# A change to a kernel

A Trainium2 kernel in raw Bass. Each change is traced through the code before it is run; then its result is given, and at the end why.

## The inputs

The reference program's inputs, by name, type and shape:

~~~text
x: float32 [1, 1024, 128]
ctx_1024: float32 [1, 6404, 128]
L0_attn_W_in: float32 [512, 128]
L0_attn_W_conv: float32 [256, 1, 4]
L0_attn_W_xproj: float32 [40, 256]
L0_attn_W_dt: float32 [256, 8]
L0_attn_b_dt: float32 [256]
L0_attn_A_log: float32 [256, 16]
L0_attn_D: float32 [256]
L0_attn_W_out: float32 [128, 256]
L0_xattn_w_q: float32 [128, 128]
L0_xattn_w_kv: float32 [128, 16]
L0_xattn_w_concat: float32 [128, 128]
L0_ffn_sW1: float32 [1, 128, 512]
L0_ffn_sb1: float32 [1, 512]
L0_ffn_sW2: float32 [1, 512, 128]
L0_ffn_sb2: float32 [1, 128]
L0_ffn_rW1: float32 [15, 128, 256]
L0_ffn_rb1: float32 [15, 256]
L0_ffn_rW2: float32 [15, 256, 128]
L0_ffn_rb2: float32 [15, 128]
L0_ffn_gW: float32 [128, 15]
L0_ffn_gb: float32 [15]
L1_attn_w_qkv: float32 [128, 384]
L1_attn_b_qkv: float32 [384]
L1_attn_a_q: float32 [8, 16]
L1_attn_b_q: float32 [16, 8]
L1_attn_a_v: float32 [8, 16]
L1_attn_b_v: float32 [16, 8]
L1_attn_w_proj: float32 [128, 128]
L1_attn_b_proj: float32 [128]
L1_xattn_Wk: float32 [128, 128]
L1_xattn_Wv: float32 [128, 128]
L1_xattn_bv: float32 [128]
L1_xattn_Wq: float32 [128, 128]
L1_xattn_bq: float32 [128]
L1_xattn_Wo: float32 [128, 128]
L1_xattn_bo: float32 [128]
L1_ffn_Wg: float32 [8, 128]
L1_ffn_W1: float32 [8, 256, 128]
L1_ffn_b1: float32 [8, 256]
L1_ffn_W2: float32 [8, 256, 128]
L1_ffn_b2: float32 [8, 256]
L1_ffn_W3: float32 [8, 128, 256]
L1_ffn_b3: float32 [8, 128]
~~~

## The kernel

This version passes the check below. Parts that the changes do not touch are left out, as marked.

~~~python
from contextlib import ExitStack
import concourse.bass as bass
from concourse import mybir
F32 = mybir.dt.float32
BF16 = mybir.dt.bfloat16
F32R = mybir.dt.float32r
ALU = mybir.AluOpType
ACT = mybir.ActivationFunctionType
AX = mybir.AxisListType
P = 128
D = 128
T = 1024
NT = T // P
HALF = 512
H = 16
HD = D // H
# ... lines 17 to 27 left out
        self.eng, self.sem, self.n = eng, sem, 0
# ... lines 29 to 34 left out
        self.nc, self.dram, self.ctx = nc, dram, ctx
        self.norms = 0
    def sb(self, name, shape, dt=F32, ctx=None):
        return (ctx or self.ctx).enter_context(self.nc.sbuf_tensor("sb_" + name, shape, dt))
    def ps(self, name, shape, ctx, dt=F32):
        return ctx.enter_context(self.nc.psum_tensor("ps_" + name, shape, dt))
    def sem(self, name):
        return self.ctx.enter_context(self.nc.semaphore(name))
# ... lines 43 to 47 left out
    k.x_tok = k.sb("x_tok", [P, NT, D])
    k.x_T = k.sb("x_T", [P, T])
    k.ident = k.sb("ident", [P, P])
# ... lines 51 to 64 left out
        def _(pool):
            nc.gpsimd.memset(k.ident[:], 0.0).then_inc(k.ident_zeroed, 1)
            pool.wait_ge(k.ident_zeroed, 1)
            nc.gpsimd.affine_select(out=k.ident[:], in_=k.ident[:], compare_op=ALU.not_equal, fill=1.0, base=0,
                                    pattern=[[-1, P]], channel_multiplier=1).then_inc(k.ident_ready, 1)
        @block.vector
        def _(dve):
            nc.vector.memset(k.ones_b[:], 1.0)
            dve.wait_ge(k.ident_ready, 1)
            nc.vector.tensor_reduce(k.half_sel_q[:], k.ident[:].rearrange("p (g w c) -> p g w c", w=2, c=2 * HD)[:, :, 1, :],
                                    AX.XY, ALU.add, negate=True)
            nc.vector.tensor_reduce(k.half_sel[:], k.ident[:].rearrange("p (g w c) -> p g w c", w=2, c=HD)[:, :, 1, :],
                                    AX.XY, ALU.add, negate=True).then_inc(k.sel_step, 1)
            nc.vector.memset(k.shift_one[:], 0.0).then_inc(k.sel_step, 1)
            dve.wait_ge(k.sel_step, 2)
            for lo in (TERMS, P // 2 + TERMS):
                nc.vector.memset(k.half_sel[lo:lo + 32, :], 1.0)
                nc.vector.memset(k.shift_one[lo:lo + 32, :], 1.0)
            nc.vector.tensor_scalar(k.minus_low[:], k.ident[:], k.half_sel_q[:], None, ALU.mult)
            nc.vector.tensor_copy(k.ident_b[:], k.ident[:]).then_inc(k.consts_ready, 1)
def residual_norm(k, tag, branch, added=False, store=None, turned=None):
    nc = k.nc
    with ExitStack() as tmp:
# ... lines 88 to 93 left out
        turned = k.ps(tag + "_turned", [P, T], tmp) if turned is None else turned
# ... lines 95 to 97 left out
        with nc.Block() as block:
# ... lines 99 to 118 left out
            def _(act):
                nc.scalar.preload_act_table(ACT.Sqrt)
                act.wait_ge(k.var_ready, n + 1)
                nc.scalar.activation(sd[:], var[:], ACT.Sqrt).then_inc(k.sd_ready, 1)
                if store is None:
                    for h in range(2):
                        act.wait_ge(k.turned_ready, 2 * n + h + 1)
                        nc.scalar.copy(k.x_T[:, h * HALF:(h + 1) * HALF], turned[:, h * HALF:(h + 1) * HALF])
            @block.tensor
            def _(pe):
                if store is None:
                    for t in range(NT):
                        pe.wait_ge(k.tile_ready, NT * n + t + 1)
                        ins = nc.tensor.transpose(turned[:, t * P:(t + 1) * P], k.x_tok[:, t, :], k.ident[:])
                        if t % 4 == 3:
                            ins.then_inc(k.turned_ready, 1)
            @block.sync
            def _(sp):
                if store is not None:
                    for h in range(2):
                        sp.wait_ge(k.tile_ready, NT * n + 4 * h + 4)
                        sp.dma_start(store[:, 4 * h:4 * h + 4, :], k.x_tok[:, 4 * h:4 * h + 4, :]).then_inc(stored, 16)
                    sp.wait_ge(stored, 32)
# ... lines 142 to 174 left out
        d, sem = k.dram, self.loaded
# ... lines 176 to 255 left out
        self.k.nc.scalar.activation(self.columns(r), self.bank(r), ACT.Identity, bias=self.k.shift_one[:]).then_inc(self.k_high, 1)
# ... lines 257 to 268 left out
def mamba(k):
    nc, d = k.nc, k.dram
    DI, NS, DR, KC = 2 * D, 16, D // 16, 4
    ROWS = DR + 2 * NS
    LOADS = 6
    GROUPS, SLOTS = 2, NS // 2
    DEPTH = 3
    ctx = ExitStack()
    with ctx:
# ... lines 278 to 315 left out
        gated, out_ready = k.sem("y_gated"), k.sem("mamba_out_ready")
# ... lines 317 to 323 left out
        out_ps = wide(2).rearrange("p (t e) -> p t e", t=NT)
# ... lines 325 to 334 left out
        def add_read(pe, n, s):
# ... lines 336 to 339 left out
            for h in range(2):
                ins = nc.tensor.matmul(half(y[s], h), k.ident[:], read[:, s, h * HALF:(h + 1) * HALF], start=False, stop=True,
                                       skip_group_check=True)
# ... lines 343 to 349 left out
        with nc.Block() as block:
            @block.sync
            def _(sp):
# ... lines 353 to 370 left out
                for i, made in ((0, dbc_high), (1, dbc_low)):
                    sp.wait_ge(made, 1)
                    for g in range(GROUPS):
                        first = DR + g * SLOTS
                        sp.dma_start(b_rows[32 * g + i:32 * g + i + 1, :, :].bitcast(F32), dbc_half[i][first:first + SLOTS, :].bitcast(F32)).then_inc(b_moved, 16)
# ... lines 376 to 385 left out
            def _(pool):
                keys.replicate(pool, w_kv)
                nc.gpsimd.memset(ones[:].bitcast(F32), 1.0).then_inc(keys.rep_ready, 1)
                keys.replicate_queries(pool)
                for n in range(NS):
                    c_is_loaded(pool, n)
                    for s in range(2):
                        if n == NS - 1 and s == 1:
                            break
                        pool.wait_ge(scanned, 2 * n + s + 1)
                        if n > 0:
                            pool.wait_ge(y_added, 2 * (n - 1) + s + 1)
                        nc.gpsimd.tensor_tensor(read[:, s, :], state[:, s, :], c_all[:, n % DEPTH, :], ALU.mult).then_inc(read_ready, 1)
            @block.tensor
            def _(pe):
# ... lines 401 to 435 left out
                for s in range(2):
                    for h in range(2):
                        nc.tensor.matmul(half(y[s], h), diag[:, s, :], xc[:, s, h * HALF:(h + 1) * HALF], start=True, stop=True,
                                         skip_group_check=True)
# ... lines 440 to 452 left out
                pe.wait_ge(gated, 2)
# ... lines 454 to 459 left out
            def _(act):
                act.wait_ge(in_loaded, 32)
                keys.load(act, 1)
                act.dma_start(k.x_tok[:], d["x"].rearrange("b (t p) d -> p (b t) d", p=P)).then_inc(k.x_loaded, 16)
                link = Chain(act, act_step)
                for s in range(2):
                    act.wait_ge(xz_ready, s + 1)
                    nc.scalar.copy(xpad[:, s, PAD:PAD + T], xz[s]).then_inc(xpad_ready, 1)
# ... lines 468 to 479 left out
                nc.scalar.copy(dbc_half[0], dbc).then_inc(dbc_high, 1)
# ... lines 481 to 485 left out
                for s in range(2):
                    nc.scalar.activation(soft[:, s, :], soft[:, s, :], ACT.Ln, bias=1.0).then_inc(log_ready, 1)
# ... lines 488 to 498 left out
            def _(dve):
# ... lines 500 to 534 left out
                for n in range(NS):
                    for s in range(2):
                        if n == 0:
                            dve.wait_ge(log_ready, s + 1)
                            dve.wait_ge(keys.k_done, keys.LATE)
                            nc.vector.tensor_tensor(delta[:, s, :], delta[:, s, :], soft[:, s, :], ALU.add).then_inc(delta_ready, 1)
# ... lines 541 to 543 left out
                        nc.vector.tensor_tensor(drive[s], drive[s], u[:, s, :], ALU.mult).then_inc(driven, 1)
# ... lines 545 to 548 left out
                        nc.vector.tensor_tensor_scan(state[:, s, :], decay[:, s, :], drive[s], 0.0, ALU.mult, ALU.add).then_inc(scanned, 1)
# ... lines 550 to 552 left out
                nc.vector.tensor_tensor(read[:, 1, :], state[:, 1, :], c_all[:, (NS - 1) % DEPTH, :], ALU.mult).then_inc(last_read, 1)
                for r in range(keys.LATE, keys.LATE + 3):
                    keys.halve(dve, r)
                for s in range(2):
                    dve.wait_ge(y_added, 2 * NS - 1 + s)
                    nc.vector.tensor_tensor(read[:, s, :], y[s], zs[:, s, :], ALU.mult).then_inc(gated, 1)
# ... lines 559 to 561 left out
def context_attention(k):
# ... lines 563 to 573 left out
    ctx = ExitStack()
    with ctx:
# ... lines 576 to 578 left out
        with ExitStack() as tmp:
# ... lines 580 to 630 left out
            def rows(blk):
# ... lines 632 to 667 left out
            def take_shift(eng, copy, blk, half):
# ... lines 669 to 671 left out
                copy(q_stack[lo:lo + 2, blk // 2, cols], bank((blk, half))[0:2, :]).then_inc(shift_ready[half], 1)
# ... lines 673 to 685 left out
            def subtract_high(pe, i):
                pe.wait_ge(q_high, i + 1)
                nc.tensor.matmul(q_bank(i), k.minus_low[:], q_rows(i), start=False, stop=True,
                                 skip_group_check=True).then_inc(q_minus, 1)
            def copy_queries(act, i, ready, done):
                act.wait_ge(ready, i + 1)
                nc.scalar.copy(q_rows(i), q_bank(i).rearrange("p (t c) -> p t c", t=4)).then_inc(done, 1)
# ... lines 693 to 701 left out
            def take_values(act):
                act.wait_ge(v_ready, 1)
                nc.scalar.copy(k.val_ones[:, 0:NCH - 1, 0:HD], v_ps[:, 0:NCH - 1, :])
                nc.scalar.copy(k.val_ones[0:TAIL, NCH - 1, 0:HD], v_ps[0:TAIL, NCH - 1, :]).then_inc(v_taken, 1)
# ... lines 706 to 777 left out
            def take_acc(act, blk):
                act.wait_ge(pv_done, (blk + 1) * NCH)
                nc.scalar.copy(gathered[:, blk, :], acc_ps[:, 0:QUART]).then_inc(acc_used, 1)
# ... lines 781 to 815 left out
            with nc.Block() as block:
                @block.tensor
                def _(pe):
# ... lines 819 to 851 left out
                def _(act):
# ... lines 853 to 857 left out
                    for u in range(TILES):
# ... lines 859 to 866 left out
                        if u == FIRST_TURN:
                            take_shift(act, nc.scalar.copy, 0, "A")
                    for i in held_jobs[0:2]:
                        copy_job(act, i, job_bank(i))
                    take_shift(act, nc.scalar.copy, 0, "B")
# ... lines 872 to 877 left out
                def _(pool):
                    nc.gpsimd.memset(q_first[HALF_P:P, :].bitcast(F32), 0.0)
                    for h in range(HB):
                        pool.wait_ge(q_done, h + 1)
                        nc.gpsimd.tensor_copy(q_first[0:HALF_P, h * P:(h + 1) * P],
                                              q_stack[0:HALF_P, 0, h * P:(h + 1) * P].bitcast(F32)).then_inc(first_ready, 1)
                @block.vector
                def _(dve):
                    link = k.chain(dve)
                    for blk in range(NB):
                        for u in range(TILES):
                            maximum(dve, blk, u)
                            if u == TILES // 2 - 1:
                                negate(dve, link, blk, "A")
                        negate(dve, link, blk, "B")
        with ExitStack() as tmp:
            merged = k.sb("merged", [P, NT, D], F32, tmp)
            k.out_ps = k.ps("xattn0_out_ps", [P, NT, D], tmp)
            finish_heads(k, "xattn0", gathered, merged, w_out, k.out_ps, by_tile=True)
            residual_norm(k, "norm1", k.out_ps)
    k.layer0.close()
def finish_heads(k, tag, gathered, merged, w_out, out_ps, by_tile):
    nc = k.nc
    with ExitStack() as tmp:
        turn_ps = k.ps(tag + "_turn_ps", [P, 4, 4, P], tmp)
        recip = k.sb(tag + "_recip", [P, 4, 4, 4], F32, tmp)
        turned, used, recip_ready = k.sem(tag + "_turned"), k.sem(tag + "_turn_used"), k.sem(tag + "_recip")
        projection = Projection(k, tag, merged, w_out, out_ps, tmp)
        per_m = gathered.shape[2] // P
        M = gathered.shape[1]
        GROUPS = M * per_m // 4
        with nc.Block() as block:
            @block.tensor
            def _(pe):
                for g in range(GROUPS):
                    if g >= 4:
                        pe.wait_ge(used, g - 3)
                    for i in range(4):
                        w = g * 4 + i
                        m, s = w // per_m, w % per_m
                        ins = nc.tensor.transpose(turn_ps[:, g % 4, i, :], gathered[:, m, s * P:(s + 1) * P], k.ident[:])
                    ins.then_inc(turned, 1)
                    if by_tile and g >= 2:
                        pe.wait_ge(used, g - 1)
                        projection.turn(pe, g - 2)
                pe.wait_ge(used, GROUPS)
                for t in range(NT - 2 if by_tile else 0, NT):
                    projection.turn(pe, t)
                projection.multiply(pe)
            @block.scalar
            def _(act):
                projection.copy(act)
            @block.vector
            def _(dve):
                for g in range(GROUPS):
                    dve.wait_ge(turned, g + 1)
                    rows = turn_ps[:, g % 4, :, :].rearrange("p i (q r) -> p i q r", q=4)
                    nc.vector.reciprocal(recip[:, g % 4, :, :], rows[:, :, :, HD]).then_inc(recip_ready, 1)
                    dve.wait_ge(recip_ready, g + 1)
                    for i in range(4):
                        src = turn_ps[:, g % 4, i, :].rearrange("p (q r) -> p q r", q=4)[:, :, 0:HD]
# ... lines 939 to 944 left out
                        ins = nc.vector.tensor_tensor(dst, src, recip[:, g % 4, i, :].unsqueeze(2).to_broadcast([P, 4, HD]),
                                                      ALU.mult)
                    ins.then_inc(used, 1)
class Projection:
    def __init__(self, k, tag, merged, w_out, out_ps, ctx):
        self.k, self.merged, self.w_out, self.out_ps = k, merged, w_out, out_ps
        self.back_ps = k.ps(tag + "_back_ps", [P, T], ctx)
        self.merged_T = k.sb(tag + "_merged_T", [P, T], F32, ctx)
        self.back, self.back_copied = k.sem(tag + "_back"), k.sem(tag + "_back_copied")
    def turn(self, pe, t):
        ins = self.k.nc.tensor.transpose(self.back_ps[:, t * P:(t + 1) * P], self.merged[:, t, :], self.k.ident[:])
        if t % 4 == 3:
            ins.then_inc(self.back, 1)
    def copy(self, act):
        for h in range(2):
            act.wait_ge(self.back, h + 1)
            self.k.nc.scalar.copy(self.merged_T[:, h * HALF:(h + 1) * HALF],
                                  self.back_ps[:, h * HALF:(h + 1) * HALF]).then_inc(self.back_copied, 1)
    def multiply(self, pe):
        for t in range(NT):
            if t % 4 == 0:
                pe.wait_ge(self.back_copied, t // 4 + 1)
            self.k.nc.tensor.matmul(self.out_ps[:, t, :], self.merged_T[:, t * P:(t + 1) * P], self.w_out[:],
                                    start=True, stop=True)
def choose(nc, link, values, width, pads, n_top, lowest, top8, wanted, left, chosen):
    mark = 2.0 * lowest
    for t in range(NT):
        ins = nc.vector.max(top8[:, t, :], values[:, t, :])
    link(ins)
    link(nc.vector.tensor_copy(wanted[:, :, 0:n_top], top8[:, :, 0:n_top]))
    for t in range(NT):
        ins = nc.vector.match_replace(left[:, t, :], wanted[:, t, :], values[:, t, :], mark)
    link(ins)
    link(nc.vector.tensor_scalar(chosen, left[:, :, 0:width], mark, None, ALU.is_equal))
def experts0(k):
# ... lines 980 to 985 stand in the diff
    with ctx:
# ... lines 987 to 1002 stand in the diff
        total = k.sb("e0_total", [P, NT], F32, ctx)
        top8 = k.sb("e0_top8", [P, NT, 8], F32, ctx)
        wanted = k.sb("e0_wanted", [P, NT, 8], F32, ctx)
        left = k.sb("e0_left", [P, NT, E + PADS], F32, ctx)
# ... lines 1007 to 1069 stand in the diff
                ins.then_inc(logits_ready, 1)
# ... lines 1071 to 1082 stand in the diff
                nc.scalar.preload_act_table(ACT.Gelu)
            def copy_gates(act):
                act.wait_ge(turned, 1)
                nc.scalar.copy(gates_T[:], turn_ps).then_inc(turn_copied, 1)
            def choose_gates(dve):
                link = k.chain(dve)
                def spread(x, n):
# ... lines 1090 to 1096 stand in the diff
                link(nc.vector.tensor_reduce(top[:], logits[:], AX.X, ALU.max))
                nc.vector.tensor_tensor(logits[:], logits[:], spread(top, E), ALU.subtract).then_inc(shifted, 1)
                dve.wait_ge(exp_ready, 1)
                link(nc.vector.tensor_reduce(total[:], weights[:, :, 0:E], AX.X, ALU.add))
# ... lines 1101 to 1158 stand in the diff
    nc = k.nc
    LORA = 32.0 / Params.RANK
    HALF_P = P // 2
    NB = H
    QUART = T // 4
    NRANGE = 2
    TILES = NT * NRANGE
    EXPS = 2 * NT
    PLACES = 4
    BUFS = 4
    ctx = ExitStack()
    with ctx:
        q_stack = k.sb("s_q_stack", [P, H // 2, T], F32R, ctx)
        key_stack = k.sb("s_key_stack", [P, H // 2, T], F32R, ctx)
        val = k.sb("s_val_ones", [P, NT, H, 32], F32, ctx)
        gathered = k.sb("s_gathered", [P, H, QUART], F32, ctx)
        w_proj, b_proj = k.params.s_w_proj, k.params.s_b_proj
        with ExitStack() as tmp:
            w, b_feat = k.params.s_w, k.params.s_b_feat
            lora_a, lora_b = k.params.s_lora_a, k.params.s_lora_b
            mask = k.sb("s_mask", [P, H, HD], F32, tmp)
            mix = k.sb("s_mix", [P, 2, D], F32, tmp)
# ... lines 1181 to 1186 left out
            banks = k.ps("s_ps", [P, 8, HALF], tmp)
# ... lines 1188 to 1207 left out
            def product(x):
                kind, half = divmod(x % 4, 2)
                return kind, x // 4, slice(half * HALF, (half + 1) * HALF)
            def stack_of(x):
                kind, pair, cols = product(x)
                return (q_stack if kind else key_stack)[:, pair, cols]
            def make_stack(pe, x):
                if x >= len(MADE_IN):
                    pe.wait_ge(halved, x - len(MADE_IN) + 1)
                kind, pair, cols = product(x)
                nc.tensor.matmul(banks[:, MADE_IN[x % 4], :], rep[:, kind, pair, :], plain[:, 1 - kind, cols], start=True,
                                 stop=True).then_inc(made, 1)
            def high_half(act, x):
                act.wait_ge(made, x + 1)
                if product(x)[0]:
                    ins = nc.scalar.copy(stack_of(x), banks[:, MADE_IN[x % 4], :])
                else:
                    ins = nc.scalar.activation(stack_of(x), banks[:, MADE_IN[x % 4], :], ACT.Identity, bias=k.shift_one[:])
                ins.then_inc(high, 1)
            def halve(dve, x):
                dve.wait_ge(high, x + 1)
                nc.vector.scalar_tensor_tensor(out=stack_of(x), in0=stack_of(x).bitcast(F32),
                                               scalar=(k.half_sel_q if product(x)[0] else k.half_sel)[:],
                                               in1=banks[:, MADE_IN[x % 4], :], op0=ALU.mult, op1=ALU.add).then_inc(halved, 1)
            def head(blk):
                return blk // 2 + H // 2 * (blk % 2)
            def rows(blk):
# ... lines 1235 to 1240 left out
            for b in range(NB):
                now = [[] for _ in range(EXPS)]
# ... lines 1243 to 1261 left out
            def max_tile(pe, blk, u):
                t, r = divmod(u, NRANGE)
                nc.tensor.matmul(bank((blk, u)), q_stack[rows(blk), blk // 2, t * P:(t + 1) * P],
                                 key_stack[rows(blk), blk // 2, r * HALF:(r + 1) * HALF], start=True,
# ... lines 1266 to 1312 left out
            def take_acc(act, blk):
                act.wait_ge(pv_done, (blk + 1) * NT)
                nc.scalar.copy(gathered[:, head(blk), :], acc_ps[:, 0:QUART]).then_inc(acc_used, 1)
# ... lines 1316 to 1350 left out
            with nc.Block() as block:
                @block.gpsimd
                def _(pool):
# ... lines 1354 to 1383 left out
                def _(pe):
# ... lines 1385 to 1416 left out
                def _(act):
                    for n, i in enumerate((1, 0, 2)):
                        act.wait_ge(raw_ready, n + 1)
                        nc.scalar.activation(plain[:, i, :], plain_ps(i), ACT.Identity,
                                             bias=b_feat[:, i:i + 1]).then_inc(plain_ready, 1)
# ... lines 1422 to 1434 left out
                def _(dve):
# ... lines 1436 to 1438 left out
                    for i in range(2):
                        link(nc.vector.tensor_tensor(mix[:, i, :], mix_ps[:, i, :], mask[:].rearrange("p h e -> p (h e)"),
                                                     ALU.mult))
                        nc.vector.tensor_tensor(mix[:, i, :], mix[:, i, :], k.ident[:], ALU.add).then_inc(mix_ready, 1)
# ... lines 1443 to 1459 left out
        with ExitStack() as tmp:
            merged = k.sb("s_merged", [P, NT, D], F32, tmp)
            out_ps = k.ps("s_out_ps", [P, NT, D], tmp)
            finish_heads(k, "self", gathered, merged, w_proj, out_ps, by_tile=False)
            residual_norm(k, "norm3", out_ps)
def context_attention1(k):
# ... lines 1466 to 1469 left out
    GROUPS = [(c, min(4, NCH - c)) for c in range(0, NCH, 4)]
    NG = len(GROUPS)
    SCALE = float(D) ** -0.5
    ctx = ExitStack()
    with ctx:
# ... lines 1475 to 1478 left out
        with ExitStack() as tmp:
# ... lines 1480 to 1482 left out
            with nc.Block() as block:
                @block.tensor
                def _(pe):
                    for h in range(2):
                        nc.tensor.matmul(q_ps[:, h * HALF:(h + 1) * HALF], w_q[:], k.x_T[:, h * HALF:(h + 1) * HALF],
                                         start=True, stop=True).then_inc(q_ready, 1)
                @block.gpsimd
                def _(pool):
                    nc.gpsimd.tensor_tensor(k.x_tok[:], k.x_tok[:], b_out[:].unsqueeze(1).to_broadcast([P, NT, D]), ALU.add)
                @block.vector
                def _(dve):
                    nc.vector.tensor_scalar(b_scaled[:], b_q[:], SCALE, None, ALU.mult).then_inc(scaled, 1)
                @block.scalar
                def _(act):
                    act.wait_ge(scaled, 1)
                    for h in range(2):
                        act.wait_ge(q_ready, h + 1)
                        nc.scalar.activation(q_T[:, h * HALF:(h + 1) * HALF], q_ps[:, h * HALF:(h + 1) * HALF],
                                             ACT.Identity, bias=b_scaled[:], scale=SCALE)
                    nc.scalar.preload_act_table(ACT.Exp)
        with ExitStack() as tmp:
            q_buf = k.sb("x1_q_buf", [P, 2, P], F32, tmp)
            scores = k.sb("x1_scores", [P, 2, CTX], F32, tmp)
            turned = k.sb("x1_turned", [P, 2, HALF], F32, tmp)
# ... lines 1507 to 1512 left out
            turn_ps = k.ps("x1_turn_ps", [P, 2, HALF], tmp)
# ... lines 1514 to 1589 left out
            def fetch_query(dve, p, s):
                t = tile_of(p, s)
                src = q_T[:, t * P:(t + 1) * P] if isinstance(p, int) else q_T[:, bass.ds(t * P, P)]
                nc.vector.tensor_copy(q_buf[:, s, :], src).then_inc(q_ready, 1)
            def tile_on_dve(dve, p, s, nxt):
# ... lines 1595 to 1604 left out
                nc.vector.tensor_reduce(total[:, s:s + 1], sums[:, s, :], AX.X, ALU.add).then_inc(summed, 1)
# ... lines 1606 to 1610 left out
                nc.vector.scalar_tensor_tensor(out=out, in0=acc_ps[:, s, 0:D], scalar=recip[:, s:s + 1], in1=b_v[:],
                                               op0=ALU.mult, op1=ALU.add).then_inc(merged_ready, 1)
            def exponentiate(act, p, s, r):
# ... lines 1614 to 1619 left out
                nc.scalar.activation(scores[:, s, c0:c0 + cols], scores[:, s, c0:c0 + cols], ACT.Exp,
                                     bias=neg[:, s:s + 1], accum_out=sums[:, s, r:r + 1]).then_inc(exp_done, 1)
# ... lines 1622 to 1634 left out
            with nc.Block() as block:
                @block.tensor
                def _(pe):
                    for g in range(NG):
                        score_step(pe, 0, 0, g)
                    tile_on_pe(pe, 0, 0, (0, 1))
                    tile_on_pe(pe, 0, 1, (1, 0))
                    with nc.tensor.Fori(1, LAST) as p:
                        tile_on_pe(pe, p, 0, (p, 1))
                        tile_on_pe(pe, p, 1, (p + 1, 0))
                    tile_on_pe(pe, LAST, 0, (LAST, 1))
                    tile_on_pe(pe, LAST, 1, None)
                @block.vector
                def _(dve):
                    fetch_query(dve, 0, 0)
                    for r in range(NR):
                        take_range(dve, 0, 0, r)
                    tile_on_dve(dve, 0, 0, (0, 1))
                    tile_on_dve(dve, 0, 1, (1, 0))
                    with nc.vector.Fori(1, LAST) as p:
                        tile_on_dve(dve, p, 0, (p, 1))
                        tile_on_dve(dve, p, 1, (p + 1, 0))
                    tile_on_dve(dve, LAST, 0, (LAST, 1))
                    tile_on_dve(dve, LAST, 1, None)
                @block.scalar
                def _(act):
                    exponentiate(act, 0, 0, 0)
                    tile_on_act(act, 0, 0, (0, 1))
                    tile_on_act(act, 0, 1, (1, 0))
                    with nc.scalar.Fori(1, LAST) as p:
                        tile_on_act(act, p, 0, (p, 1))
                        tile_on_act(act, p, 1, (p + 1, 0))
                    tile_on_act(act, LAST, 0, (LAST, 1))
                    tile_on_act(act, LAST, 1, None)
        with ExitStack() as tmp:
            out_ps = k.ps("x1_out_ps", [P, NT, D], tmp)
            projection = Projection(k, "x1", merged, w_out, out_ps, tmp)
            with nc.Block() as block:
                @block.tensor
                def _(pe):
                    for t in range(NT):
                        projection.turn(pe, t)
                    projection.multiply(pe)
                @block.scalar
                def _(act):
                    projection.copy(act)
            residual_norm(k, "norm4", out_ps)
def experts1(k, store=None):
    nc, d = k.nc, k.dram
    E, F, TOP = 8, 2 * P, 2
    PADS = 8 - TOP
    LOWEST = -1e38
    ctx = ExitStack()
    with ctx:
        w1 = k.sb("e1_w1", [P, 2, F], F32, ctx)
        w2 = k.sb("e1_w2", [P, 2, F], F32, ctx)
        w3 = k.sb("e1_w3", [P, 2, 2, D], F32, ctx)
        wg, b1, b2, b3 = k.params.e1_wg, k.params.e1_b1, k.params.e1_b2, k.params.e1_b3
        acc = k.sb("e1_acc", [P, NT, D], F32, ctx)
        gates = k.sb("e1_gates", [P, NT, E], F32, ctx)
        gate_act = k.sb("e1_silu", [P, 2, T], F32, ctx)
        hidden = k.sb("e1_hidden", [P, 2, 2, T], F32, ctx)
        up_loaded = [k.sem(f"e1_w12_slot{i}_loaded") for i in range(2)]
        down_loaded = [k.sem(f"e1_w3_slot{i}_loaded") for i in range(2)]
        out_done, added = k.sem("e1_out_done"), [k.sem("e1_added_even"), k.sem("e1_added_odd")]
        def load_up(sp, e, s):
            for buf, n in ((w1, "W1"), (w2, "W2")):
                sp.dma_start(buf[:, s, :], one(d[f"L1_ffn_{n}_T"], e)).then_inc(up_loaded[s], 16)
        def load_down(sp, e, s):
            sp.dma_start(w3[:, s, :, :], one(d["L1_ffn_W3_T"], e).rearrange("(f p) m -> p f m", p=P)).then_inc(
# ... lines 1705 to 1709 left out
        chosen = k.sb("e1_chosen", [P, NT, E], F32, ctx)
        raised = k.sb("e1_raised", [P, NT, E], F32, ctx)
        total = k.sb("e1_total", [P, NT], F32, ctx)
        gates_T = k.sb("e1_gates_T", [E, T], F32, ctx)
        scores_ready, shifted, exp_ready = (k.sem("e1_scores_ready"), k.sem("e1_shifted"),
                                                  k.sem("e1_exp_ready"))
        gates_ready, turned, turn_copied, b3_ready = (k.sem("e1_gates_ready"), k.sem("e1_turned"),
                                                      k.sem("e1_turn_copied"), k.sem("e1_b3_ready"))
        with ExitStack() as tmp:
            a_ps = k.ps("e1_a_ps", [P, T], tmp)
            b_ps = k.ps("e1_b_ps", [P, T], tmp)
            out_ps = k.ps("e1_out_ps", [P, 2, NT, D], tmp)
            score_ps = out_ps[:, 0, :, 0:E]
            b3_ps = out_ps[:, 0, :, :]
            turn_ps = out_ps[0:E, 1, :, :].rearrange("e t d -> e (t d)")
            acc_ready = k.sem("e1_acc_ready")
            a_ready, b_ready, silu_done, hidden_done = (k.sem("e1_a_ready"), k.sem("e1_b_ready"), k.sem("e1_silu_done"),
                                                        k.sem("e1_hidden_done"))
            def up(pe, e, s, f, uses):
                pe.wait_ge(up_loaded[s], 32 * (uses + 1))
# ... lines 1730 to 1737 left out
            def down(pe, e, s, uses, part):
                if part == 0:
                    pe.wait_ge(hidden_done, 2 * e + 2)
                    pe.wait_ge(down_loaded[s], 16 * (uses + 1))
                    if not (isinstance(uses, int) and uses == 0):
                        pe.wait_ge(added[s], uses)
# ... lines 1744 to 1747 left out
                if part:
                    ins.then_inc(out_done, 1)
            def activate(act, e, s, f):
# ... lines 1751 to 1753 left out
                nc.scalar.activation(gate_act[:, f, :], a_ps[:], ACT.Silu,
                                     bias=b1[:, bass.ds(2 * e + f, 1)]).then_inc(silu_done, 1)
            def combine(dve, e, s, f):
                dve.wait_ge(b_ready, 2 * e + f + 1)
                dve.wait_ge(silu_done, 2 * e + f + 1)
                nc.vector.scalar_tensor_tensor(out=hidden[:, s, f, :], in0=b_ps[:], scalar=b2[:, bass.ds(2 * e + f, 1)],
                                               in1=gate_act[:, f, :], op0=ALU.add, op1=ALU.mult).then_inc(hidden_done, 1)
            def add_up(dve, e, s, uses):
                dve.wait_ge(out_done, e + 1)
                if not (isinstance(e, int) and e == 0):
                    dve.wait_ge(added[1 - s], uses + s)
                for t in range(NT):
                    ins = nc.vector.scalar_tensor_tensor(out=acc[:, t, :], in0=out_ps[:, s, t, :],
                                                         scalar=gates[:, t, bass.ds(e, 1)], in1=acc[:, t, :],
                                                         op0=ALU.mult, op1=ALU.add)
                ins.then_inc(added[s], 1)
            def load_early(sp):
                for s in range(2):
                    load_up(sp, s, s)
                    load_down(sp, s, s)
# ... lines 1774 to 1811 left out
            with nc.Block() as block:
                @block.sync
                def _(sp):
                    load_early(sp)
                    with nc.sync.Fori(1, E // 2) as p:
                        for s in range(2):
                            sp.wait_ge(b_ready, 4 * p + 2 * s - 2)
                            load_up(sp, 2 * p + s, s)
                            if s == 1:
                                sp.wait_ge(out_done, 2 * p - 1)
                                load_down(sp, 2 * p, 0)
                        sp.wait_ge(out_done, 2 * p)
                        load_down(sp, 2 * p + 1, 1)
# ... lines 1825 to 1830 left out
                def _(pe):
                    score(pe)
                    for f in range(2):
                        up(pe, 0, 0, f, 0)
                    turn_gates(pe)
                    pe.wait_ge(acc_ready, 1)
                    pe_step(pe, 1, 1, 0, 0)
                    with nc.tensor.Fori(1, E // 2) as p:
                        pe_step(pe, 2 * p, 0, p, p - 1)
                        pe_step(pe, 2 * p + 1, 1, p, p)
                    for part in range(2):
                        down(pe, E - 1, 1, E // 2 - 1, part)
                @block.scalar
                def _(act):
                    raise_scores(act)
                    activate(act, 0, 0, 0)
                    activate(act, 0, 0, 1)
                    copy_gates(act)
                    activate(act, 1, 1, 0)
                    activate(act, 1, 1, 1)
                    with nc.scalar.Fori(1, E // 2) as p:
                        for s in range(2):
                            for f in range(2):
                                activate(act, 2 * p + s, s, f)
                @block.vector
                def _(dve):
# ... lines 1857 to 1912 left out
~~~

## The check

Each version is built for the chip and then run in the instruction-level simulator with its race detector on. The run must end, and the outputs must be finite and agree with the reference within bounds. A version can fail by a data race, a semaphore race, a deadlock, NaN or inf, wrong values, a read of memory that it has not written, or a refusal by the build. The simulator fills memory that was never written with NaN and refuses most reads of bytes that still belong to an earlier tile.

## Change 1, to the kernel above

~~~diff
--- before.py
+++ after.py
@@ -980,6 +980,7 @@
     nc, d = k.nc, k.dram
     E, F, TOP = 15, 2 * P, 3
     STEPS = E + 2
+    SLOTS = 2
     PADS = 8 - TOP
     LOWEST = -1.0
     ctx = ExitStack()
@@ -987,16 +988,14 @@
         w1 = k.sb("e0_w1", [P, 2, F], F32, ctx)
         w2 = k.sb("e0_w2", [P, 2, 2, D], F32, ctx)
         gw, gb, b1, b2 = k.params.e0_gw, k.params.e0_gb, k.params.e0_b1, k.params.e0_b2
-        acc = k.sb("e0_acc", [P, NT, D], F32, ctx)
-        gates = k.sb("e0_gates", [P, NT, STEPS], F32, ctx)
+        gates = k.sb("e0_gates", [P, NT, E + 1], F32, ctx)
         hidden = k.sb("e0_hidden", [P, 2, 2, T], F32, ctx)
+        rows = k.sb("e0_gate_rows", [P, SLOTS, T], F32, ctx)
+        total_T = k.sb("e0_total_T", [P, T], F32, ctx)
         w1_loaded = [k.sem(f"e0_w1_slot{i}_loaded") for i in range(2)]
         w2_loaded = [k.sem(f"e0_w2_slot{i}_loaded") for i in range(2)]
-        out_done, added = k.sem("e0_out_done"), [k.sem("e0_added_even"), k.sem("e0_added_odd")]
-        def load_w1(sp, s, src):
-            sp.dma_start(w1[:, s, :], src).then_inc(w1_loaded[s], 16)
-        def load_w2(sp, s, src):
-            sp.dma_start(w2[:, s, :, :], src.rearrange("(f p) m -> p f m", p=P)).then_inc(w2_loaded[s], 16)
+        row_loaded = [k.sem(f"e0_row_slot{i}_loaded") for i in range(SLOTS)]
+        gate_dram = nc.dram_tensor("e0_gate_dram", (E, T), F32, kind="Internal").ap()
         logits = k.sb("e0_logits", [P, NT, E], F32, ctx)
         top = k.sb("e0_top", [P, NT], F32, ctx)
         weights = k.sb("e0_weights", [P, NT, E + PADS], F32, ctx)
@@ -1007,63 +1006,70 @@
         chosen = k.sb("e0_chosen", [P, NT, E], F32, ctx)
         gates_T = k.sb("e0_gates_T", [E + 1, T], F32, ctx)
         logits_ready, shifted, exp_ready = k.sem("e0_logits_ready"), k.sem("e0_shifted"), k.sem("e0_exp_ready")
-        gates_ready, turned, turn_copied, b2_ready = (k.sem("e0_gates_ready"), k.sem("e0_turned"),
-                                                      k.sem("e0_turn_copied"), k.sem("e0_b2_ready"))
+        gates_ready, turned, turn_copied = k.sem("e0_gates_ready"), k.sem("e0_turned"), k.sem("e0_turn_copied")
+        rows_stored, total_copied = k.sem("e0_rows_stored"), k.sem("e0_total_copied")
+        aux = k.ps("e0_aux_ps", [P, NT, D], ctx)
+        aux_flat = aux[:].rearrange("p t d -> p (t d)")
+        logit_ps = aux[:, 0, :].rearrange("p (t e) -> p t e", t=NT)
+        turn_ps = aux_flat[0:E + 1, :]
         with ExitStack() as tmp:
             hid_ps = k.ps("e0_hid_ps", [P, 2, T], tmp)
-            out_ps = k.ps("e0_out_ps", [P, 2, NT, D], tmp)
-            logit_ps = out_ps[:, 0, :, 0:16]
-            b2_ps = out_ps[:, 0, :, :]
-            turn_ps = out_ps[0:E + 1, 1, :, :].rearrange("e t d -> e (t d)")
-            acc_ready = k.sem("e0_acc_ready")
-            hid_ready, gelu_done = k.sem("e0_hid_ready"), k.sem("e0_gelu_done")
-            def hid(pe, step, s, uses):
-                pe.wait_ge(w1_loaded[s], 16 * (uses + 1))
+            out_ps = k.ps("e0_out_ps", [P, T], tmp)
+            hid_ready, gelu_done, gated, out_done = (k.sem("e0_hid_ready"), k.sem("e0_gelu_done"), k.sem("e0_gated"),
+                                                     k.sem("e0_out_done"))
+            def load_w1(sp, step):
+                s = step % 2
+                if step >= 2:
+                    sp.wait_ge(hid_ready, 2 * (step - 2) + 2)
+                src = d["L0_ffn_sW1"][0][:, s * F:(s + 1) * F] if step < 2 else d["L0_ffn_rW1"][step - 2]
+                sp.dma_start(w1[:, s, :], src).then_inc(w1_loaded[s], 16)
+            def load_w2(sp, step):
+                s = step % 2
+                if step >= 2:
+                    sp.wait_ge(out_done, step - 1)
+                src = d["L0_ffn_sW2"][0][s * F:(s + 1) * F, :] if step < 2 else d["L0_ffn_rW2"][step - 2]
+                sp.dma_start(w2[:, s, :, :], src.rearrange("(f p) m -> p f m", p=P)).then_inc(w2_loaded[s], 16)
+            def load_row(sp, e):
+                if e >= SLOTS:
+                    sp.wait_ge(gated, 2 * (e - SLOTS) + 2)
+                sp.dma_start(rows[:, e % SLOTS, :], gate_dram[e:e + 1, :].to_broadcast([P, T])).then_inc(row_loaded[e % SLOTS], 16)
+            def hid(pe, step):
+                s = step % 2
+                pe.wait_ge(w1_loaded[s], 16 * (step // 2 + 1))
                 for f in range(2):
-                    if not (isinstance(step, int) and step == 0):
+                    if step > 0:
                         pe.wait_ge(gelu_done, 2 * step - 1 + f)
                     for h in range(2):
                         ins = nc.tensor.matmul(hid_ps[:, f, h * HALF:(h + 1) * HALF], w1[:, s, f * P:(f + 1) * P],
                                                k.x_T[:, h * HALF:(h + 1) * HALF], start=True, stop=True)
                     ins.then_inc(hid_ready, 1)
-            def out(pe, step, s, uses):
-                pe.wait_ge(gelu_done, 2 * step + 2)
-                pe.wait_ge(w2_loaded[s], 16 * (uses + 1))
-                if not (isinstance(uses, int) and uses == 0):
-                    pe.wait_ge(added[s], uses)
-                for t in range(NT):
-                    for f in range(2):
-                        ins = nc.tensor.matmul(out_ps[:, s, t, :], hidden[:, s, f, t * P:(t + 1) * P], w2[:, s, f, :],
-                                               start=(f == 0), stop=(f == 1))
+            def out(pe, step):
+                s = step % 2
+                pe.wait_ge(w2_loaded[s], 16 * (step // 2 + 1))
+                for f in range(2):
+                    if step < 2:
+                        pe.wait_ge(gelu_done, 2 * step + f + 1)
+                    else:
+                        pe.wait_ge(gated, 2 * (step - 2) + f + 1)
+                    for h in range(2):
+                        ins = nc.tensor.matmul(out_ps[:, h * HALF:(h + 1) * HALF], w2[:, s, f, :],
+                                               hidden[:, s, f, h * HALF:(h + 1) * HALF], start=(step == 0 and f == 0),
+                                               stop=(step == STEPS - 1 and f == 1), skip_group_check=True)
                 ins.then_inc(out_done, 1)
-            def gelu(act, step, s):
-                if not (isinstance(step, int) and step < 2):
-                    act.wait_ge(out_done, step - 1)
+            def gelu(act, step):
+                s = step % 2
                 for f in range(2):
+                    if step >= 2:
+                        act.wait_ge(out_done, step - 1)
                     act.wait_ge(hid_ready, 2 * step + f + 1)
                     nc.scalar.activation(hidden[:, s, f, :], hid_ps[:, f, :], ACT.Gelu,
-                                         bias=b1[:, bass.ds(2 * step + f, 1)]).then_inc(gelu_done, 1)
-            def add_up(dve, step, s, uses):
-                dve.wait_ge(out_done, step + 1)
-                if s == 1:
-                    dve.wait_ge(added[0], uses + 1)
-                elif not (isinstance(uses, int) and uses == 0):
-                    dve.wait_ge(added[1], uses)
-                for t in range(NT):
-                    ins = nc.vector.scalar_tensor_tensor(out=acc[:, t, :], in0=out_ps[:, s, t, :],
-                                                         scalar=gates[:, t, bass.ds(step, 1)], in1=acc[:, t, :],
-                                                         op0=ALU.mult, op1=ALU.add)
-                ins.then_inc(added[s], 1)
-            def next_w1(sp, e, s):
-                sp.wait_ge(hid_ready, 2 * e + 2)
-                load_w1(sp, s, one(d["L0_ffn_rW1"], e))
-            def next_w2(sp, e, s):
-                sp.wait_ge(out_done, e + 1)
-                load_w2(sp, s, one(d["L0_ffn_rW2"], e))
-            def load_early(sp):
-                for s in range(2):
-                    load_w1(sp, s, d["L0_ffn_sW1"][0][:, s * F:(s + 1) * F])
-                    load_w2(sp, s, d["L0_ffn_sW2"][0][s * F:(s + 1) * F, :])
+                                         bias=b1[:, 2 * step + f:2 * step + f + 1]).then_inc(gelu_done, 1)
+            def gate(dve, step):
+                s, e = step % 2, step - 2
+                dve.wait_ge(row_loaded[e % SLOTS], 16 * (e // SLOTS + 1))
+                for f in range(2):
+                    dve.wait_ge(gelu_done, 2 * step + f + 1)
+                    nc.vector.tensor_tensor(hidden[:, s, f, :], hidden[:, s, f, :], rows[:, e % SLOTS, :], ALU.mult).then_inc(gated, 1)
             def score(pe):
                 for t in range(NT):
                     ins = nc.tensor.matmul(logit_ps[:, t, 0:E], k.x_T[:, t * P:(t + 1) * P], gw[:], start=True, stop=True)
@@ -1071,12 +1077,17 @@
             def turn_gates(pe):
                 pe.wait_ge(gates_ready, 1)
                 for t in range(NT):
-                    ins = nc.tensor.transpose(turn_ps[:, t * P:(t + 1) * P], gates[:, t, 1:STEPS], k.ident[:])
+                    ins = nc.tensor.transpose(turn_ps[:, t * P:(t + 1) * P], gates[:, t, :], k.ident[:])
                 ins.then_inc(turned, 1)
+            def add_b2(pe):
                 pe.wait_ge(turn_copied, 1)
+                for h in range(2):
+                    nc.tensor.matmul(out_ps[:, h * HALF:(h + 1) * HALF], b2[:], gates_T[:, h * HALF:(h + 1) * HALF],
+                                     start=False, stop=False, skip_group_check=True)
+            def turn_back(pe):
+                pe.wait_ge(total_copied, 2)
                 for t in range(NT):
-                    ins = nc.tensor.matmul(b2_ps[:, t, :], gates_T[:, t * P:(t + 1) * P], b2[:], start=True, stop=True)
-                ins.then_inc(b2_ready, 1)
+                    nc.tensor.transpose(aux[:, t, :], total_T[:, t * P:(t + 1) * P], k.ident[:])
             def raise_logits(act):
                 act.wait_ge(shifted, 1)
                 nc.scalar.activation(weights[:, :, 0:E], logits[:], ACT.Exp).then_inc(exp_ready, 1)
@@ -1090,7 +1101,7 @@
                     return x[:].unsqueeze(2).to_broadcast([P, NT, n])
                 nc.vector.memset(weights[:, :, E:E + PADS], LOWEST)
                 nc.vector.memset(wanted[:], LOWEST)
-                nc.vector.memset(gates[:, :, 0:2], 1.0)
+                nc.vector.memset(gates[:, :, 0:1], 1.0)
                 dve.wait_ge(logits_ready, 1)
                 link(nc.vector.tensor_tensor(logits[:], logit_ps[:, :, 0:E], gb[:].unsqueeze(1).to_broadcast([P, NT, E]),
                                              ALU.add))
@@ -1101,58 +1112,64 @@
                 link(nc.vector.reciprocal(total[:], total[:]))
                 link(nc.vector.tensor_tensor(weights[:, :, 0:E], weights[:, :, 0:E], spread(total, E), ALU.mult))
                 choose(nc, link, weights, E, PADS, TOP, LOWEST, top8, wanted, left, chosen[:])
-                nc.vector.tensor_tensor(gates[:, :, 2:STEPS], weights[:, :, 0:E], chosen[:], ALU.mult).then_inc(gates_ready, 1)
-                dve.wait_ge(b2_ready, 1)
-                nc.vector.scalar_tensor_tensor(out=acc[:], in0=k.x_tok[:], scalar=2.0, in1=b2_ps, op0=ALU.mult, op1=ALU.add).then_inc(acc_ready, 1)
-            PAIRS = (STEPS - 1) // 2
+                nc.vector.tensor_tensor(gates[:, :, 1:E + 1], weights[:, :, 0:E], chosen[:], ALU.mult).then_inc(gates_ready, 1)
             with nc.Block() as block:
                 @block.sync
                 def _(sp):
-                    load_early(sp)
-                    next_w1(sp, 0, 0)
-                    with nc.sync.Fori(0, PAIRS - 1) as p:
-                        next_w1(sp, 2 * p + 1, 1)
-                        next_w2(sp, 2 * p, 0)
-                        next_w1(sp, 2 * p + 2, 0)
-                        next_w2(sp, 2 * p + 1, 1)
-                    next_w2(sp, E - 1, 0)
+                    for step in range(2):
+                        load_w1(sp, step)
+                        load_w2(sp, step)
+                    load_w1(sp, 2)
+                    load_w1(sp, 3)
+                    load_w2(sp, 2)
+                    sp.wait_ge(turn_copied, 1)
+                    sp.dma_start(gate_dram, gates_T[1:E + 1, :]).then_inc(rows_stored, 16)
+                    sp.wait_ge(rows_stored, 16)
+                    for e in range(SLOTS):
+                        load_row(sp, e)
+                    for step in range(3, STEPS):
+                        if step + 1 < STEPS:
+                            load_w1(sp, step + 1)
+                        load_w2(sp, step)
+                        if SLOTS <= step - 1 < E:
+                            load_row(sp, step - 1)
+                @block.gpsimd
+                def _(pool):
+                    nc.gpsimd.tensor_tensor(k.x_tok[:], k.x_tok[:], k.x_tok[:], ALU.add)
                 @block.tensor
                 def _(pe):
                     score(pe)
-                    hid(pe, 0, 0, 0)
-                    hid(pe, 1, 1, 0)
+                    hid(pe, 0)
+                    hid(pe, 1)
+                    out(pe, 0)
                     turn_gates(pe)
-                    pe.wait_ge(acc_ready, 1)
-                    out(pe, 0, 0, 0)
-                    hid(pe, 2, 0, 1)
-                    out(pe, 1, 1, 0)
-                    with nc.tensor.Fori(1, PAIRS) as p:
-                        hid(pe, 2 * p + 1, 1, p)
-                        out(pe, 2 * p, 0, p)
-                        hid(pe, 2 * p + 2, 0, p + 1)
-                        out(pe, 2 * p + 1, 1, p)
-                    out(pe, STEPS - 1, 0, PAIRS)
+                    hid(pe, 2)
+                    out(pe, 1)
+                    hid(pe, 3)
+                    add_b2(pe)
+                    for step in range(2, STEPS):
+                        out(pe, step)
+                        if step + 2 < STEPS:
+                            hid(pe, step + 2)
+                    turn_back(pe)
                 @block.scalar
                 def _(act):
                     raise_logits(act)
-                    gelu(act, 0, 0)
+                    gelu(act, 0)
+                    gelu(act, 1)
                     copy_gates(act)
-                    gelu(act, 1, 1)
-                    with nc.scalar.Fori(1, PAIRS) as p:
-                        for s in range(2):
-                            gelu(act, 2 * p + s, s)
-                    gelu(act, STEPS - 1, 0)
+                    for step in range(2, STEPS):
+                        gelu(act, step)
+                    act.wait_ge(out_done, STEPS)
+                    nc.scalar.copy(total_T[:, 0:HALF], out_ps[:, 0:HALF]).then_inc(total_copied, 1)
                 @block.vector
                 def _(dve):
                     choose_gates(dve)
-                    dve.wait_ge(acc_ready, 1)
-                    add_up(dve, 0, 0, 0)
-                    add_up(dve, 1, 1, 0)
-                    with nc.vector.Fori(1, PAIRS) as p:
-                        for s in range(2):
-                            add_up(dve, 2 * p + s, s, p)
-                    add_up(dve, STEPS - 1, 0, PAIRS)
-        residual_norm(k, "norm2", acc, added=True)
+                    for step in range(2, STEPS):
+                        gate(dve, step)
+                    dve.wait_ge(out_done, STEPS)
+                    nc.vector.tensor_copy(total_T[:, HALF:T], out_ps[:, HALF:T]).then_inc(total_copied, 1)
+        residual_norm(k, "norm2", aux)
 def one(ap, e):
     return ap[bass.ds(e, 1)].rearrange("o a b -> (o a) b")
 def self_attention(k):
~~~

### Trace

1. Hunks in order.
 - Constants: `SLOTS = 2`.
 - Buffers: `acc` goes, `gates` shrinks to `[P, NT, E + 1]`. `rows`, `total_T`, `row_loaded` and the DRAM tensor `gate_dram` (15 x 1024) are new.
 - PSUM: `aux` (2 banks) is in `ctx`; `hid_ps` (4) and `out_ps` (now 2) are in `tmp`. Logits and turned gates move to `aux`.
 - Helpers: loads take a step; `load_row`, `gate`, `add_b2` and `turn_back` are new; `add_up` goes. `out` writes a transposed [D, T] sum over all 17 steps.
 - `choose_gates`: ones in column 0, gates in 1:16. The b2 combination is dropped.
 - Block: loops are unrolled, Pool doubles `x_tok`, ACT and DVE copy out halves, and `residual_norm(k, "norm2", aux)` runs without `added=True`.

2. Space. PSUM: `aux` 8*128*4 = 4 KiB, `hid_ps` 8 KiB, `out_ps` 4 KiB: 16 KiB, exactly eight banks, as the old 8 + 8. `residual_norm` stands outside `tmp`, so there `aux` (2 banks) and `turned` (2) coexist. SBUF: -4 KiB for `acc`, +8 KiB `rows`, +4 KiB `total_T`, about +8 KiB. The full total cannot be formed; the local buffers printed here are modest (hidden 16 KiB, w1 and w2 4 KiB). Semaphores: four go, five come.

3. Algebra. `w2[:, s, f, :]` as stationary is [128 of F, D] and `hidden[:, s, f, half]` is [128 of F, 512], giving [D, 512]. Both contractions start at partition 0. In `add_b2`, `b2[:]` is [16, D] and `gates_T` half is [16, 512]: also [D, 512]. The gate for token t*128+p is `gates[p, t, 1+e]`, turned to `gates_T[1+e, t*128+p]`, stored as `gate_dram[e, ...]`. `rows` is broadcast to all partitions, and columns of `hidden` are the same tokens. Scaling hidden by a token's gate before W2 equals scaling the output after it. Steps 0 and 1 are the shared halves with gate 1; column 0 of `gates` carries the shared b2 once, as the old slice `1:STEPS` did.

4. Accumulation bits. Does any `start=True` clear a running sum? `start=(step == 0 and f == 0)` fires for h=0 and h=1, each exactly one 2 KiB bank. Everything later there has `start=False`: step 0 f=1, step 1, `add_b2`, steps 2 to 16. The Trainium skill's PSUM page says a first matmul clears only its own bank; `hid` and the transposes hit other banks. `add_b2` comes after `out(pe, 0)` and `out(pe, 1)` on PE, whose matmuls complete in program order, so the bits are already set. The last one, step 16 f=1, has `stop=True` for both halves. Nothing is lost.

5. `aux` sharing. `logit_ps` is the first 128 columns as 8 x 16, written by `score`, read by DVE after `logits_ready`. `turn_gates` overwrites after `gates_ready`, which increments behind that read on DVE's linked chain. ACT reads after `turned`. `turn_back` waits `total_copied` 2; ACT's increment follows its `copy_gates` read, so bank reuse is ordered. The transposes cover all of `aux[:, t, :]` for t=0..7 and restore token-major layout.

6. hid and gelu. `hid(step)` waits `gelu_done` 2*step-1+f: for step 1, 1 and 2; for step 2, 3 and 4; for step 16, 31 and 32. Each is precisely the previous step's read of that f pair of banks. `gelu(step)` for step 2 waits `out_done` 1, for step 9 waits 8, for 16 waits 15: the `out` that last read the slot. The earlier `gate` on that slot is covered too, since `out` waited on `gated` before reading.

7. gate and out. For step 2, e=0: row slot 0 at 16, `gelu_done` 5 and 6, then `gated` 1 and 2. `out(2)` waits `gated` 1, 2. Step 9, e=7: slot 1 at 64, `gelu_done` 19, 20, `gated` 15, 16; `out` waits 15, 16. Step 16, e=14: slot 0 at 128; slot 0 gets e=0,2,...,14, eight loads, 128. `gated` 29, 30. Both operands of the multiply are SBUF tensors starting at partition 0, so the quadrant hang does not arise.

8. DMA semaphores shared by successive loads. Could two be in flight? `load_row(2)` waits `gated` 2, and gate for e=0 itself waited `row_loaded[0]` 16. `load_w1(2)` waits `hid_ready` 2, which `hid(0)` reaches only after `w1_loaded[0]` 16; `load_w2(2)` waits `out_done` 1 likewise. One load per slot is outstanding, and the same waits guard the overwrites.

9. DRAM bounce. The store waits `turn_copied` 1, then `sp.wait_ge(rows_stored, 16)` stands before the first `load_row`. The DMA page says queue placement orders nothing and the full count does; that full count is waited for. Partition start 1 applies to a DMA operand, not a compute operand. All 15 rows are written before reading.

10. Deadlock walk.
 - SP: w1(2) needs hid(0), w1(3) needs hid(1), w2(2) needs out(0), all ahead of `turn_gates` on PE.
 - ACT: exp, gelu(0), gelu(1), then `copy_gates`. hid(1) needs gelu(0); out(0) follows; `turn_gates` needs only DVE's choice. hid(2) needs w1(2) and gelu(1); hid(3) needs gelu(2), which ACT reaches after `copy_gates` with `out_done` 1 met.
 - `add_b2` needs `turn_copied`. out(2) needs gate(2), which needs row 0, which SP issues after the store.
 - SP loop, step 3: w1(4) needs hid(2), w2(3) needs out(1), row 2 needs gate(2). All are reachable before out(3).
 - Step 9: w1(10) needs hid(8), w2(9) needs out(7), row 8 needs gate(8), which needs row 6 (iteration 7) and gelu(8), which needs out(6). PE runs out(6), hid(8), out(7), hid(9), and none of those needs anything later on SP.
 - Step 15: w1(16), w2(15), row 14. Step 16: w2(16) needs `out_done` 15; `load_row(15)` is skipped by `< E`.
 No cycle.

11. Ending. `out_done` reaches 17. ACT reads bank 0 of `out_ps`, DVE bank 1; PE is past both, so no bank collision. `total_copied` has increments from two engines, but its only wait is for 2, the total, so neither order can satisfy it early.

12. `x_tok`. Before, `acc` held 2*x plus the sum with `added=True`. Now Pool makes 2*x in SBUF and the norm is called as for norm1, with a PSUM handle. Does anything read `x_tok` in this block? The sole reader, the `scalar=2.0` op, is deleted. Whether the norm adds `x_tok` to the branch stands in left-out lines; the printed calls for norm1 and norm3 have that same form. Pool's write and PE's last transposes carry no increment and rest on the Block's end, whose code is not printed.

13. Weighing. No fault follows from the printed lines. The riskiest new access is the broadcast row read through DRAM, closed by `sp.wait_ge(rows_stored, 16)`; next is the long accumulation across interleaved matmuls, closed by separate banks and the single start. Remaining doubt lies in unseen norm lines, the SBUF and semaphore totals, and builder handling of the internal DRAM tensor. The forecast is a pass.

Verdict before the run: it passes the check (chance of passing: 88 in 100).

### Result

The version passed the check. It also gave the right result on a Trainium2 chip.

## Why change 1 passed

A near version deadlocked:

~~~text
DeadlockException: Deadlock detected!
simulate(): machine quiescent with 21 timeline(s) still parked — deadlock:
  Core 0: SP waits for DVE, DVE waits for SP.
  The program has branches, so an instruction said to be still to come may never run.
  Core 0: SP is stuck at I-20310 (DMACopy, kernel.py:1035): e0_gated (Sem192) is 4 and must be >= 6. DVE I-20807 (TensorTensor, kernel.py:1072) would add 1, but comes 1 instruction after I-20806, where DVE is stuck; 25 more instructions would add to it.
[cut]
~~~

From that version to this one:

~~~diff
--- before.py
+++ after.py
@@ -1132,6 +1132,6 @@
                             load_w1(sp, step + 1)
                         load_w2(sp, step)
-                        if step < E:
-                            load_row(sp, step)
+                        if SLOTS <= step - 1 < E:
+                            load_row(sp, step - 1)
                 @block.gpsimd
                 def _(pool):
~~~

The place most easily broken is the loading of gate rows: the row index must continue where `for e in range(SLOTS)` stopped. That loop loads rows 0 and 1, and the main loop starts at step 3, so row 2 comes first only through `load_row(sp, step - 1)`. Steps 3 to 15 then load rows 2 to 14; `SLOTS <= step - 1 < E` drops row 15 at step 16.

The near version called `load_row(sp, step)`: step 3 loaded row 3 after `e0_gated` reached 4, and no call loaded row 2. At step 4, `load_row` for row 4 waits for 2*(4-2)+2 = 6. DVE's `gate` at step 4 has e = 2 and waits for `row_loaded[0]` at 32, while slot 0 has had one load, 16. That is likely the wait at I-20806. The message fits: `e0_gated` is 4 and must be 6, with 26 of 30 increments left (I-20807 and 25 more).

The rule comes from the code: each row a `gate` waits for must be issued by SP before any SP wait that needs that same `gate`. Here row 2 waits for 2, row 3 for 4, row 4 for 6, each reached with rows already issued.

The trace in hindsight. The forecast was right. Step 10 decided it: it walked SP's order against `gate`, with row 2 at loop step 3, row 6 at "iteration 7", row 8 at step 9 and row 14 at step 15, which is the shift by one that the near version lacked. Step 7's count of eight loads in slot 0, 128, agrees with rows 0, 2 to 14. Step 2 left the SBUF total open, step 5 leaned on the unprinted chain, and step 12 on unprinted norm lines and the Block's end. The simulator pass and the right chip result settle the space, the norm's form and the internal DRAM tensor for this kernel; a right chip result alone would not prove every ordering.

To carry over. When a prefetch loop takes over from a prologue that filled the first slots, list the indices loaded by both: each must appear once, and be issued before any wait on the same queue that its consumer must satisfy.
